# A change to a kernel

A Trainium2 kernel in raw Bass. Each change is traced through the code before it is run; then its result is given, and at the end why.

## The inputs

From the reference program:

~~~python
kernel_name = 'mk_adj_resnorm_d4_adj_r2_a3e782'
~~~

The reference program's inputs, by name, type and shape:

~~~text
x: float32 [64, 128, 128]
adj: float32 [128, 128]
L0_gnn_W1: float32 [256, 128]
L0_gnn_b1: float32 [256]
L0_gnn_g1: float32 [256]
L0_gnn_be1: float32 [256]
L0_gnn_W2: float32 [128, 256]
L0_gnn_b2: float32 [128]
L0_gnn_g2: float32 [128]
L0_gnn_be2: float32 [128]
L1_gnn_W1: float32 [128, 128]
L1_gnn_b1: float32 [128]
L1_gnn_W2: float32 [128, 128]
L1_gnn_b2: float32 [128]
L2_gnn_W_lin: float32 [128, 128]
L2_gnn_W_val: float32 [128, 128]
L2_gnn_a: float32 [4, 32]
L2_gnn_W_out: float32 [128, 128]
L2_gnn_src: int32 [256]
L2_gnn_dst: int32 [256]
L3_gnn_Wg0: float32 [128, 128]
L3_gnn_bg0: float32 [128]
L3_gnn_Wg1: float32 [128, 128]
L3_gnn_bg1: float32 [128]
L3_gnn_Wih: float32 [4, 512, 128]
L3_gnn_Whh: float32 [4, 512, 128]
L3_gnn_bih: float32 [4, 512]
L3_gnn_bhh: float32 [4, 512]
~~~

## The kernel

This version passes the check below. Parts that the changes do not touch are left out, as marked.

~~~python
from contextlib import ExitStack
import numpy as np
import concourse.bass as bass
from concourse import mybir
from concourse.alu_op_type import AluOpType as ALU
FP = mybir.dt.float32
ACT = mybir.ActivationFunctionType
AX = mybir.AxisListType
B, N, D = 64, 128, 128
HID = 256
E = 256
HEADS = 4
DH = D // HEADS
SKIPS = 4
TPG = 4
GW = TPG * D
G = B // TPG
NC0 = HID // 128
EPS = 1e-5
SLOPE = 0.2
COLS = ["b1a", "b1b", "g1a", "g1b", "be1a", "be1b", "b2", "g2", "be2", "l1b1", "l1b2", "bg0", "bg1", "att"]
COL = {name: k for k, name in enumerate(COLS)}
BIH = len(COLS)
BHH = BIH + 4 * SKIPS
NCOL = BHH + 4 * SKIPS
MATS = ["w1a", "w1b", "w2a", "w2b", "l1w1", "l1w2", "wlin", "wval", "wout", "wg0", "wg1"]
MAT = {name: k * 128 for k, name in enumerate(MATS)}
PROBES = 15
PASSES = 3
MID = N // 2
ROUNDS = 2
CUT = 16
DEFLATE = 2.0 * np.sqrt(2.0) / (8.0 * 2.0 ** -24)
TINY = 1e-30
FAR = 1e30
FIRST = 8
SECOND = FIRST + 3 * G + 3
TURN = SECOND + 2 * G + 2
assert TURN + G < N - 2
UNIT_B = {1: 4, 2: 8, 3: 8, 4: 16}
GATE_FN = [ACT.Sigmoid, ACT.Sigmoid, ACT.Tanh, ACT.Sigmoid]
def steps(eng, step, lag):
    head = lag + 2 + lag % 2
    for s in range(head):
        step(s, s % 2)
    with eng.Fori(head, G - 1, 2) as s:
        step(s, 0)
        step(s + 1, 1)
    for s in range(G, G + lag):
        step(s, s % 2)
def on(s, lag):
    return not isinstance(s, int) or 0 <= s - lag < G
def since(g, n):
    return not isinstance(g, int) or g >= n
def build(nc, x, adj, adj_t, cols, mats, wih, whh, edges, out, stop=99):
    ctx = ExitStack()
    with ctx:
        def sb(name, *shape, dt=FP):
            return ctx.enter_context(nc.sbuf_tensor(name, [N, *shape], dt))
        def sem(name):
            return ctx.enter_context(nc.semaphore(name))
        bank = [ctx.enter_context(nc.psum_tensor(f"bank{k}", [128, 512], FP)) for k in range(8)]
        X = sb("X", B * D)
        H = sb("H", NC0 * B * N)
        V2 = H[:, 0:B * D]
        HT = H[:, B * D:2 * B * D]
        OT = sb("OT", B * N)
# ... lines 68 to 75 left out
        ident = identw[:, 1:N + 1]
# ... lines 77 to 85 left out
        A = sb("A", N)
        QT = sb("QT", N)
        VB = sb("VB", N)
        VV = [VB, sb("VC", N)]
        WW = sb("WW", N)
        rowb = sb("rowb", N)
        WB = sb("WB", N)
        scr = sb("scr", N)
        scr2 = sb("scr2", N)
        diag = sb("diag", N)
        off = sb("off", N + 1)
# ... lines 97 to 106 left out
        Z = sb("Z", N)
        gam = sb("gam", N)
        sg = sb("sg", 96)
        ZT = sb("ZT", N)
        U = sb("U", N)
        UT = sb("UT", N)
        buf = [[sb(f"buf{k}{h}", GW) for h in range(2)] for k in range(3)]
        feed = [sb(f"feed{h}", GW) for h in range(2)]
        wide = [sb(f"wide{h}", 2 * GW) for h in range(2)]
        st0 = sb("st0", NC0, G, 6)
        st1 = sb("st1", G, 6)
# ... lines 118 to 131 left out
        both = sb("both", E)
# ... lines 133 to 137 left out
        far_b = sb("far_b", E)
        a_blk = sb("a_blk", HEADS)
        le, pr, scf, scb = [OT[:, k * 2 * E:(k + 1) * 2 * E].rearrange("p (c e) -> p c e", c=2) for k in range(4)]
        logit, attn = [OT[:, k * 2 * E:(k + 1) * 2 * E].rearrange("p (c e) -> p c e", c=2) for k in (4, 5)]
        bsum = sb("bsum", 4 * SKIPS)
        gate = [OT[:, h * 4 * GW:(h + 1) * 4 * GW].rearrange("p (g c) -> p g c", g=4) for h in range(2)]
        cell = [OT[:, (8 + h) * GW:(9 + h) * GW] for h in range(2)]
        tcel = [OT[:, (10 + h) * GW:(11 + h) * GW] for h in range(2)]
        hprev = [OT[:, (12 + h) * GW:(13 + h) * GW] for h in range(2)]
        fc = [OT[:, (14 + h) * GW:(15 + h) * GW] for h in range(2)]
        s_adj, s_x, s_store = sem("adj_in"), sem("x_in"), sem("stored")
        s_mat, s_w = sem("matrices_in"), sem("lstm_edges_in")
        s_const = sem("constants_built")
        s_vec = sem("vector_done")
        s_sq, s_sqr = sem("sqrt_asked"), sem("sqrt_done")
        s_pe, s_ask = sem("tensor_done"), sem("tensor_asked")
        s_row, s_rowc = sem("a_updated"), sem("row_copied")
        s_spread = sem("row_spread")
        s_xturn, s_xcol, s_t, s_flag = sem("x_turned"), sem("x_column_ready"), sem("t_ready"), sem("flags_ready")
        s_xrow, s_prow, s_wcol = sem("x_row_ready"), sem("p_row_ready"), sem("p_column_ready")
        s_vcol, s_vq, s_qt = sem("vcol_ready"), sem("v_qt_done"), sem("qt_updated")
        s_act, s_acta = sem("act_done"), sem("act_asked")
        def stage_sems(prefix, names):
            return {n: sem(f"{prefix}_{n}") for n in names.split()}
        a0 = stage_sems("l0a", "agg agg_copied hid hid_copied")
        c0 = stage_sems("l0c", "relu mm copied")
        d0 = stage_sems("l0d", "affine tr added")
        f1 = stage_sems("l1", "normed fed agg agg_copied hid hid_relu val val_copied res added")
        g2 = stage_sems("l2a", "normed fed tr tr_copied proj q_copied v_copied gath gath_copied lrelu logit logit_copied")
        h2 = stage_sems("l2b", "vals weighted agg agg_copied res added")
        k3 = stage_sems("l3a", "normed fed agg agg_copied lin lin_biased lin_relu agg2 agg2_copied lin2 lin2_biased lin2_relu")
        m3 = stage_sems("lstm", "gates gates_read cell tanh_cell h prod")
        o3 = stage_sems("out", "fed tr added normed")
        block = ctx.enter_context(nc.Block())
        def tile(t, g, k):
            return t[:, bass.ds(g * GW + k * D, D)]
        def group(t, g):
            return t[:, bass.ds(g * GW, GW)]
        def m(name):
            return mat[:, MAT[name]:MAT[name] + 128]
        def c(name):
            return col[:, COL[name]:COL[name] + 1]
        def sc(j):
            return sm[:, j:j + 1]
        RS, CS, DG, T0, DEG, DEG1, DC, DC1, POS, POS1, _, _, SQ, SQ1, DI, DI1, NT, NT1 = range(18)
        SIG, NRM2, SGN, LIVE, DEN, NEGC, PCOL, KDOT, VCOL, WCOL, NV, NW, TWOS = range(20, 33)
        NCV1, BETA, XCOL = range(33, 36)
        DEAD = 47
        LO, HI, STEP, LAM, CNT, GAMR, N2, MX, LABS, LMAX, ROWS = range(36, 47)
        LSTM, done = [], 0
        for w in range(1, SKIPS + 1):
            pairs = B // UNIT_B[w] // 2
            LSTM.append((w, UNIT_B[w], pairs, done))
            done += pairs * 2 * w
        def win(w, b0, i):
            n = N // w
            return HT.rearrange("p (b t) -> p b t", t=N)[:, bass.ds(b0, UNIT_B[w]), i:i + (n - 1) * w + 1:w]
        def cut(t, w):
            n = UNIT_B[w] * (N // w)
            return t[:, 0:n].rearrange("p (b v) -> p b v", b=UNIT_B[w])
        @block.sync
        def _(sp):
            sp.dma_start(adj_sb[:, :], adj).then_inc(s_adj, 16)
            sp.dma_start(adjT_sb[:, :], adj_t).then_inc(s_adj, 16)
            sp.dma_start(col[:, :], cols).then_inc(s_mat, 16)
            sp.dma_start(mat[:, :], mats).then_inc(s_mat, 16)
            for k in range(4):
                b0, b1 = k * B // 4, (k + 1) * B // 4
                sp.dma_start(X[:, b0 * D:b1 * D].rearrange("p (b d) -> p b d", d=D),
                             x[b0:b1].rearrange("b n d -> n b d")).then_inc(s_x, 16)
            sp.dma_start(edge_i[:, :], edges).then_inc(s_w, 16)
            sp.dma_start(wih_sb[:, :, :], wih).then_inc(s_w, 16)
# ... lines 210 to 216 left out
        def _(pool):
# ... lines 218 to 222 left out
            gp.affine_select(out=identw[:, :], in_=identw[:, :], compare_op=ALU.not_equal, fill=1.0, base=1,
                             pattern=[[-1, N + 2]], channel_multiplier=1).then_inc(s_const, 1)
            gp.affine_select(out=head_mask[:, :], in_=head_mask[:, :], compare_op=ALU.is_ge, fill=0.0, base=0,
                             pattern=[[-DH, HEADS]], channel_multiplier=1).then_inc(s_const, 1)
            pool.wait_ge(s_const, 5)
# ... lines 228 to 237 left out
            def feeder(src, ready, fed, used):
                def step(s, par):
                    if on(s, 0):
                        g = s
                        if ready is not None:
                            pool.wait_ge(ready, g + 1)
                        if since(g, 2):
                            pool.wait_ge(used, g - 1)
                        gp.tensor_copy(feed[par][:, :], group(src, g)).then_inc(fed, 1)
                steps(pool, step, 0)
            for k in range(N - 2):
                pool.wait_ge(s_sq, k + 2)
                gp.tensor_scalar(lives[:, k + 1:k + 2], sc(SIG), TINY, None, ALU.is_gt)
                gp.tensor_scalar(sc(DEAD), sc(SIG), TINY, FAR, ALU.is_le, ALU.mult).then_inc(s_flag, 1)
            if stop > 0:
                feeder(X, f1["normed"], f1["fed"], f1["agg"])
# ... lines 254 to 262 left out
        CONSTS = 10
        @block.vector
        def _(dve):
# ... lines 266 to 268 left out
            def did(ins):
                n[0] += 1
                ins.then_inc(s_vec, 1)
                return n[0]
            def link(ins):
                dve.wait_ge(s_vec, did(ins))
            def from_pe():
                pes[0] += 1
                dve.wait_ge(s_pe, pes[0])
            def from_sqrt():
                sqs[0] += 1
                dve.wait_ge(s_sqr, sqs[0])
            def from_act():
                acts[0] += 1
                dve.wait_ge(s_act, acts[0])
            def absolute(o, i):
                return v.scalar_tensor_tensor(out=o, in0=i, scalar=-1.0, in1=i, op0=ALU.mult, op1=ALU.max)
            def dot(o, a, b, tmp):
                return v.scalar_tensor_tensor(out=tmp, in0=a, scalar=1.0, in1=b, op0=ALU.mult, op1=ALU.mult,
                                              accum_out=o)
            def axpy(o, a, s, b):
                return v.scalar_tensor_tensor(out=o, in0=a, scalar=s, in1=b, op0=ALU.mult, op1=ALU.add)
            dve.wait_ge(s_adj, 32)
# ... lines 292 to 300 left out
            did(v.tensor_scalar(sm[:, POS:POS + 2], sm[:, DEG:DEG + 2], 0.0, None, ALU.is_gt))
            v.tensor_scalar(sm[:, DC:DC + 2], sm[:, DEG:DEG + 2], TINY, None, ALU.max).then_inc(s_sq, 1)
            from_sqrt()
            link(v.reciprocal(sm[:, DI:DI + 2], sm[:, SQ:SQ + 2]))
# ... lines 305 to 308 left out
            link(v.tensor_tensor(sm[:, DI:DI + 2], sm[:, DI:DI + 2], sm[:, POS:POS + 2], ALU.mult))
            v.tensor_copy(QT[:, :], ident).then_inc(s_ask, 1)
            link(v.tensor_tensor(scr[:, :], adj_sb[:, :], adjT_sb[:, :], ALU.add))
            link(v.tensor_scalar(A[:, :], ident, sc(DEG), None, ALU.mult))
# ... lines 313 to 317 left out
            v.scalar_tensor_tensor(out=A[:, :], in0=A[:, :], scalar=sc(DI), in1=bank[0][:, 0:N],
                                   op0=ALU.mult, op1=ALU.mult).then_inc(s_row, 1)
            def need(count):
                dve.wait_ge(s_vec, count)
            def finish_batch(stats, k, gamma, beta, width):
                for j, st in enumerate(stats):
                    link(v.bn_aggr(bnp[:, 8 + 2 * j:10 + 2 * j], st))
                mv = bnp[:, 8:8 + 2 * width].rearrange("p (j t) -> p j t", t=2)
                v.tensor_scalar(bnp[:, 12:12 + width], mv[:, :, 1], EPS, None, ALU.add).then_inc(s_acta, 1)
                from_act()
                link(v.reciprocal(bnp[:, 12:12 + width], bnp[:, 14:14 + width]))
                link(v.tensor_tensor(bnp[:, k:k + width], gamma, bnp[:, 12:12 + width], ALU.mult))
                link(v.tensor_tensor(bnp[:, 12:12 + width], mv[:, :, 0], bnp[:, k:k + width], ALU.mult))
                v.tensor_tensor(bnp[:, k + width:k + 2 * width], beta, bnp[:, 12:12 + width],
                                ALU.subtract).then_inc(s_acta, 1)
            def l0_first(k):
                if k == FIRST:
                    dve.wait_ge(s_mat, 2 * 16)
                s = k - FIRST - 2
                if 0 <= s < 3 * G and s % 3:
                    g, j = s // 3, s % 3 - 1
                    dve.wait_ge(a0["hid_copied"], 2 * g + j + 1)
                    did(v.bn_stats(st0[:, j, g, :], H[:, g * GW + j * B * N:g * GW + j * B * N + GW]))
                if s == 3 * G - 1:
                    need(n[0])
                    finish_batch([st0[:, j, :, :].rearrange("p g t -> p (g t)") for j in range(NC0)], 0,
                                 col[:, COL["g1a"]:COL["g1a"] + 2], col[:, COL["be1a"]:COL["be1a"] + 2], 2)
                s = k - SECOND - 3
                if 0 <= s < 2 * G and s % 2 == 0:
                    g = s // 2
                    dve.wait_ge(c0["copied"], g + 1)
                    did(v.bn_stats(st1[:, g, :], OT[:, g * GW:(g + 1) * GW]))
                    if g == G - 1:
                        need(n[0])
                        finish_batch([st1[:, :, :].rearrange("p g t -> p (g t)")], 4, c("g2"), c("be2"), 1)
                g = k - TURN - 1
                if 0 <= g < G:
                    dve.wait_ge(d0["tr"], g + 1)
                    v.tensor_tensor(X[:, g * GW:(g + 1) * GW], bank[6 + g % 2][:, :], X[:, g * GW:(g + 1) * GW],
                                    ALU.add).then_inc(d0["added"], 1)
            def l0_second(k):
                g = k - TURN - 1
                if 0 <= g < G:
                    dve.wait_ge(d0["added"], g + 1)
                    for i in range(TPG):
                        v.bn_stats(stx[:, g * TPG + i, :], X[:, (g * TPG + i) * D:(g * TPG + i + 1) * D])
            for t in (VV[0], VV[1], WB):
                zero = did(v.memset(t[:, :], 0.0))
            need(zero)
            from_pe()
            v.tensor_copy(VV[0][:, 1:N], bank[0][:, 1:N]).then_inc(s_xrow, 1)
            dve.wait_ge(s_xrow, 1)
            sig = did(dot(sc(SIG), VV[0][:, 2:N], VV[0][:, 2:N], scr[:, 2:N]))
            need(sig)
            axpy(sc(NRM2), VV[0][:, 1:2], VV[0][:, 1:2], sc(SIG)).then_inc(s_sq, 1)
            for k in range(N - 2):
                J, J1 = slice(k + 1, N), slice(k + 2, N)
                vv, vn = VV[k % 2], VV[(k + 1) % 2]
                a1 = vv[:, k + 1:k + 2]
                need(sig)
                zero = did(v.tensor_scalar(sc(SGN), a1, 0.0, 0.5, ALU.is_ge, ALU.subtract))
                if k:
                    dve.wait_ge(s_row, k + 1)
                    did(v.memset(WB[:, k:k + 1], 0.0))
                    zero = did(v.memset(vn[:, k:k + 2], 0.0))
                l0_first(k)
                need(zero)
                from_sqrt()
                v.tensor_tensor(off[:, k + 1:k + 2], sc(TWOS), sc(SGN), ALU.mult).then_inc(s_t, 1)
                dve.wait_ge(s_t, k + 1)
                v1 = did(v.tensor_tensor(a1, off[:, k + 1:k + 2], a1, ALU.add))
                need(v1)
                den = did(axpy(sc(DEN), a1, a1, sc(SIG)))
                l0_second(k)
                from_pe()
                dve.wait_ge(s_rowc, k + 1)
                axpy(WB[:, J], rowb[:, J], off[:, k + 1:k + 2], bank[1][:, J]).then_inc(s_prow, 1)
                need(den)
                dve.wait_ge(s_flag, k + 1)
                den = did(v.tensor_scalar(sc(DEN), sc(DEN), sc(DEAD), -0.5, ALU.max, ALU.mult))
                dve.wait_ge(s_prow, k + 1)
                kdot = did(dot(sc(KDOT), vv[:, J], WB[:, J], scr[:, J]))
                need(den)
                negc = did(v.reciprocal(sc(NEGC), sc(DEN)))
                need(negc)
                kap = did(v.tensor_tensor(sc(KDOT), sc(KDOT), sc(NEGC), ALU.mult))
                ncv = did(v.tensor_tensor(sc(NCV1), a1, sc(NEGC), ALU.mult))
                beta = did(v.tensor_tensor(sc(BETA), WB[:, k + 1:k + 2], sc(NEGC), ALU.mult))
                dve.wait_ge(s_vcol, k + 1)
                nv = did(v.tensor_tensor(sc(NV), sc(VCOL), sc(NEGC), ALU.mult))
                need(beta)
                beta = did(axpy(sc(BETA), sc(NCV1), sc(KDOT), sc(BETA)))
                if k < N - 3:
                    y = did(axpy(vn[:, J1], WB[:, J1], sc(NCV1), rowb[:, J1]))
                    b1 = vn[:, k + 2:k + 3]
                    need(y)
                    axpy(vn[:, J1], vv[:, J1], sc(BETA), vn[:, J1]).then_inc(s_xrow, 1)
                dve.wait_ge(s_wcol, k + 1)
                nw = did(v.tensor_tensor(sc(NW), bank[2][:, N + 2:N + 3], sc(NEGC), ALU.mult))
                if k < N - 3:
                    dve.wait_ge(s_xrow, k + 2)
                    sig = did(dot(sc(SIG), vn[:, k + 3:N], vn[:, k + 3:N], scr[:, k + 3:N]))
                need(nw)
                nw = did(axpy(sc(NW), sc(NV), sc(KDOT), sc(NW)))
                if k < N - 3:
                    need(sig)
                    axpy(sc(NRM2), b1, b1, sc(SIG)).then_inc(s_sq, 1)
                need(nw)
                upd = did(axpy(A[:, J], vv[:, J], sc(NW), A[:, J]))
                need(upd)
                axpy(A[:, J], WB[:, J], sc(NV), A[:, J]).then_inc(s_row, 1)
                dve.wait_ge(s_vq, k + 1)
                axpy(QT[:, :], bank[2][:, 0:N], sc(NV), QT[:, :]).then_inc(s_qt, 1)
            dve.wait_ge(s_row, N - 1)
            dve.wait_ge(s_qt, N - 2)
            v.tensor_tensor(VB[:, :], A[:, :], ident, ALU.mult)
            v.tensor_tensor(WB[:, :], A[:, :], above, ALU.mult).then_inc(s_ask, 1)
            from_pe()
            link(v.tensor_copy(diag[:, :], bank[0][:, 0:N]))
            link(v.tensor_scalar(lives[:, 1:N - 1], lives[:, 1:N - 1], -2.0, 1.0, ALU.mult, ALU.add))
            link(v.tensor_tensor(off[:, 1:N - 1], off[:, 1:N - 1], lives[:, 1:N - 1], ALU.mult))
            did(v.tensor_copy(off[:, N - 1:N], bank[0][:, 2 * N - 1:2 * N]))
            did(v.memset(off[:, 0:1], 0.0))
            link(v.memset(off[:, N:N + 1], 0.0))
            did(v.tensor_tensor(noff2[:, :], off[:, :], off[:, :], ALU.mult))
            did(absolute(scr[:, :], off[:, 0:N]))
            link(absolute(WB[:, :], off[:, 1:N + 1]))
            did(v.tensor_scalar(noff2[:, :], noff2[:, :], TINY, -1.0, ALU.max, ALU.mult))
            link(v.tensor_tensor(WB[:, :], WB[:, :], scr[:, :], ALU.add))
            did(v.tensor_tensor(VB[:, :], diag[:, :], WB[:, :], ALU.subtract))
            link(v.tensor_tensor(WB[:, :], diag[:, :], WB[:, :], ALU.add))
            did(v.tensor_reduce(sc(LO), VB[:, :], AX.X, ALU.min))
            link(v.tensor_reduce(sc(HI), WB[:, :], AX.X, ALU.max))
            link(v.tensor_tensor(sc(STEP), sc(HI), sc(LO), ALU.subtract))
            link(v.tensor_scalar(sc(STEP), sc(STEP), 1.0 / (N * PROBES + 1), None, ALU.mult))
            sh = shifted.rearrange("p (i w) -> p i w", w=PROBES)
            pv = pivots.rearrange("p (i w) -> p i w", w=PROBES)
            probe, cnt, cnt2 = sg[:, 64:64 + PROBES], sg[:, 80:80 + PROBES], sg[:, 48:48 + PROBES]
            for ps in range(PASSES):
                link(v.tensor_scalar(probe, (grid_idx if ps == 0 else probe_idx)[:, :], sc(STEP), sc(LO),
                                     ALU.mult, ALU.add))
                link(v.tensor_tensor(sh, diag[:, :].unsqueeze(2).to_broadcast([N, N, PROBES]),
                                     probe.unsqueeze(1).to_broadcast([N, N, PROBES]), ALU.subtract))
                dn = did(v.tensor_copy(pv[:, 0, :], sh[:, 0, :]))
                up = did(v.tensor_copy(pv[:, N - 1, :], sh[:, N - 1, :]))
                for i in range(1, MID + 1):
                    b = N - 1 - i
                    dve.wait_ge(s_vec, dn)
                    r_dn = did(v.reciprocal(cnt, pv[:, i - 1, :]))
                    dve.wait_ge(s_vec, up)
                    if b >= MID:
                        r_up = did(v.reciprocal(cnt2, pv[:, b + 1, :]))
                    dve.wait_ge(s_vec, r_dn)
                    dn = did(axpy(pv[:, i, :], cnt, noff2[:, i:i + 1], sh[:, i, :]))
# ... lines 472 to 478 left out
                if ps == 0:
                    link(v.tensor_tensor(sh, cnt.unsqueeze(1).to_broadcast([N, N, PROBES]),
                                         edge_idx[:, 0:N].unsqueeze(2).to_broadcast([N, N, PROBES]), ALU.is_le))
                    v.tensor_reduce(scr[:, :], sh, AX.X, ALU.add).then_inc(s_ask, 1)
                    from_pe()
                    link(axpy(sc(LO), bank[0][:, 0:1], sc(STEP), sc(LO)))
# ... lines 485 to 610 left out
            def finish_norm():
                me, mo, qe, qo = stx[:, :, 1], stx[:, :, 4], stx[:, :, 2], stx[:, :, 5]
                did(v.tensor_tensor(lnt[:, 0, :], me, mo, ALU.subtract))
                did(v.tensor_tensor(mean[:, :], me, mo, ALU.add))
                link(v.tensor_tensor(lnt[:, 1, :], qe, qo, ALU.add))
                did(v.tensor_tensor(lnt[:, 0, :], lnt[:, 0, :], lnt[:, 0, :], ALU.mult))
                did(v.tensor_scalar(mean[:, :], mean[:, :], 0.5, None, ALU.mult))
                link(v.tensor_scalar(lnt[:, 1, :], lnt[:, 1, :], 1.0 / D, EPS, ALU.mult, ALU.add))
                axpy(lnt[:, 2, :], lnt[:, 0, :], 0.25, lnt[:, 1, :]).then_inc(s_acta, 1)
                from_act()
                link(v.reciprocal(rstd[:, :], lnt[:, 3, :]))
            def normalise(g, signal):
                for k in range(TPG):
                    b = g * TPG + k
                    ins = v.tensor_scalar(tile(X, g, k), tile(X, g, k), mean[:, bass.ds(b, 1)],
                                          rstd[:, bass.ds(b, 1)], ALU.subtract, ALU.mult)
                ins.then_inc(signal, 1)
            def add_and_stats(g, src, ready, signal):
                dve.wait_ge(ready, g + 1)
                v.tensor_tensor(group(X, g), src, group(X, g), ALU.add).then_inc(signal, 1)
                dve.wait_ge(signal, g + 1)
                for k in range(TPG):
                    v.bn_stats(stx[:, bass.ds(g * TPG + k, 1), :], tile(X, g, k))
# ... lines 634 to 661 left out
            def step(s, par):
                if on(s, 0):
                    normalise(s, g2["normed"])
                if on(s, 2):
# ... lines 666 to 668 left out
                    if since(g, 2):
                        dve.wait_ge(g2["gath"], g - 1)
                    v.tensor_copy(buf[1][q][:, :], bank[1][:, :]).then_inc(g2["q_copied"], 1)
                if on(s, 3):
                    g = s - 3
                    q = (par - 3) % 2
                    dve.wait_ge(g2["gath_copied"], g + 1)
                    v.scalar_tensor_tensor(out=wide[q][:, :], in0=wide[q][:, :], scalar=SLOPE, in1=wide[q][:, :],
                                           op0=ALU.mult, op1=ALU.max).then_inc(g2["lrelu"], 1)
                if on(s, 4):
                    g = s - 4
# ... lines 680 to 695 left out
            link(v.tensor_tensor(scf[:, :, :], scf[:, :, :], scb[:, :, :], ALU.max))
            v.tensor_tensor(le[:, :, :], le[:, :, :], scf[:, :, :], ALU.subtract).then_inc(s_acta, 1)
            from_act()
            for k in range(2):
# ... lines 700 to 727 left out
            if stop <= 2:
                for g in range(G):
                    normalise(g, o3["normed"])
                return
            def biased(dst, src, bias):
                return v.tensor_tensor(dst.rearrange("p (b d) -> p b d", d=D), src.rearrange("p (b d) -> p b d", d=D),
                                       bias[:, :].unsqueeze(1).to_broadcast([N, TPG, D]), ALU.add)
            def step(s, par):
                if on(s, 0):
                    normalise(s, k3["normed"])
                if on(s, 2):
                    g = s - 2
                    dve.wait_ge(k3["lin"], g + 1)
                    if since(g, 2):
                        dve.wait_ge(k3["agg2"], g - 1)
                    biased(buf[1][par][:, :], bank[1][:, :], B0).then_inc(k3["lin_biased"], 1)
                if on(s, 4):
                    g = s - 4
# ... lines 746 to 773 left out
            def step(s, par):
                if on(s, 0):
                    add_and_stats(s, bank[par][:, :], o3["tr"], o3["added"])
# ... lines 777 to 782 left out
        def _(act):
            a = nc.scalar
            asked = [0]
            def ask():
                asked[0] += 1
                act.wait_ge(s_acta, asked[0])
            act.wait_ge(s_sq, 1)
            a.activation(sm[:, SQ:SQ + 2], sm[:, DC:DC + 2], ACT.Sqrt).then_inc(s_sqr, 1)
            def l0_norm(k):
                if k == SECOND - 2:
                    ask()
                    a.activation(bnp[:, 14:16], bnp[:, 12:14], ACT.Sqrt).then_inc(s_act, 1)
                    ask()
                if k == TURN - 1:
                    ask()
                    a.activation(bnp[:, 14:15], bnp[:, 12:13], ACT.Sqrt).then_inc(s_act, 1)
                    ask()
            def l0(k):
                s = k - FIRST - 1
                if 0 <= s < 3 * G:
                    g, j = s // 3, s % 3 - 1
                    if j < 0:
                        act.wait_ge(a0["agg"], g + 1)
                        if g:
                            act.wait_ge(a0["hid"], 2 * g)
                        a.activation(buf[0][0][:, :], bank[3][:, :], ACT.Copy).then_inc(a0["agg_copied"], 1)
                    else:
                        act.wait_ge(a0["hid"], 2 * g + j + 1)
                        a.activation(H[:, g * GW + j * B * N:g * GW + j * B * N + GW], bank[4 + j][:, :], ACT.Identity,
                                     bias=col[:, COL["b1a"] + j:COL["b1a"] + j + 1]).then_inc(a0["hid_copied"], 1)
                s = k - SECOND + 2
                if 0 <= s < 2 * G:
                    g, j = s // 2, s % 2
                    hj = H[:, g * GW + j * B * N:g * GW + j * B * N + GW]
                    a.activation(hj, hj, ACT.Relu, scale=bnp[:, j:j + 1], bias=bnp[:, 2 + j:3 + j]
                                 ).then_inc(c0["relu"], 1)
                s = k - SECOND - 2
                if 0 <= s < 2 * G and s % 2 == 0:
                    g = s // 2
                    act.wait_ge(c0["mm"], g + 1)
                    a.activation(OT[:, g * GW:(g + 1) * GW], bank[3 + g % 2][:, :], ACT.Identity, bias=c("b2")
                                 ).then_inc(c0["copied"], 1)
                g = k - TURN + 1
                if 0 <= g < G:
                    if g >= 2:
                        act.wait_ge(d0["tr"], g - 1)
                    a.activation(buf[0][g % 2][:, :], OT[:, g * GW:(g + 1) * GW], ACT.Identity, scale=bnp[:, 4:5],
                                 bias=bnp[:, 5:6]).then_inc(d0["affine"], 1)
            for k in range(N - 1):
                if k < N - 2:
                    act.wait_ge(s_xturn, k + 1)
                    a.activation(sc(XCOL), bank[1][:, 0:1], ACT.Copy).then_inc(s_xcol, 1)
                act.wait_ge(s_sq, k + 2)
                a.activation(sc(TWOS), sc(NRM2), ACT.Sqrt, scale=4.0).then_inc(s_sqr, 1)
                if k < N - 2:
                    act.wait_ge(s_spread, k + 1)
                    if k:
                        act.wait_ge(s_row, k + 1)
                    a.activation(rowb[:, k + 1:N], bank[0][:, k + 1:N], ACT.Copy).then_inc(s_rowc, 1)
                    l0_norm(k)
                    act.wait_ge(s_t, k + 1)
                    act.wait_ge(s_xcol, k + 1)
                    if k:
                        act.wait_ge(s_vq, k)
                    a.activation(sc(VCOL), ident[:, k + 1:k + 2], ACT.Identity, scale=off[:, k + 1:k + 2],
                                 bias=sc(XCOL)).then_inc(s_vcol, 1)
                    l0(k)
            ask()
            a.activation(log_adj[:, :], log_adj[:, :], ACT.Ln).then_inc(s_act, 1)
            def norm_sqrt():
                ask()
                a.activation(lnt[:, 3, :], lnt[:, 2, :], ACT.Sqrt).then_inc(s_act, 1)
            norm_sqrt()
            if stop <= 0:
                return
            def step(s, par):
                if on(s, 1):
                    g = s - 1
                    q = (par - 1) % 2
                    act.wait_ge(f1["agg"], g + 1)
                    if since(g, 2):
                        act.wait_ge(f1["hid"], g - 1)
                    a.activation(buf[0][q][:, :], bank[0][:, :], ACT.Copy).then_inc(f1["agg_copied"], 1)
                if on(s, 2):
                    g = s - 2
                    act.wait_ge(f1["hid"], g + 1)
                    if since(g, 2):
                        act.wait_ge(f1["val"], g - 1)
                    a.activation(buf[1][par][:, :], bank[2][:, :], ACT.Relu, bias=c("l1b1")
                                 ).then_inc(f1["hid_relu"], 1)
            steps(act, step, 4)
# ... lines 874 to 876 left out
            def step(s, par):
                if on(s, 1):
# ... lines 879 to 881 left out
                    if since(g, 2):
                        act.wait_ge(g2["proj"], g - 1)
                    a.activation(buf[0][q][:, :], bank[0][:, :], ACT.Copy).then_inc(g2["tr_copied"], 1)
                if on(s, 2):
                    g = s - 2
                    act.wait_ge(g2["proj"], g + 1)
                    a.activation(group(V2, g), bank[2][:, :], ACT.Copy).then_inc(g2["v_copied"], 1)
                if on(s, 3):
                    g = s - 3
# ... lines 891 to 900 left out
            def step(s, par):
                if on(s, 1):
                    g = s - 1
                    q = (par - 1) % 2
                    act.wait_ge(h2["agg"], g + 1)
                    if since(g, 2):
                        act.wait_ge(h2["res"], g - 1)
                    a.activation(buf[0][q][:, :], bank[2][:, :], ACT.Copy).then_inc(h2["agg_copied"], 1)
            steps(act, step, 2)
            norm_sqrt()
            if stop <= 2:
                return
            def step(s, par):
                if on(s, 1):
# ... lines 915 to 917 left out
                    if since(g, 2):
                        act.wait_ge(k3["lin"], g - 1)
                    a.activation(buf[0][q][:, :], bank[0][:, :], ACT.Copy).then_inc(k3["agg_copied"], 1)
                if on(s, 2):
                    g = s - 2
                    act.wait_ge(k3["lin_biased"], g + 1)
                    a.activation(buf[1][par][:, :], buf[1][par][:, :], ACT.Relu).then_inc(k3["lin_relu"], 1)
                if on(s, 3):
                    g = s - 3
                    q = (par - 3) % 2
                    act.wait_ge(k3["agg2"], g + 1)
                    if since(g, 2):
                        act.wait_ge(k3["lin2"], g - 1)
                    a.activation(buf[2][q][:, :], bank[2][:, :], ACT.Copy).then_inc(k3["agg2_copied"], 1)
                if on(s, 4):
                    g = s - 4
# ... lines 934 to 957 left out
        def _(pe):
            t = nc.tensor
            asked = [0]
            def ask():
                asked[0] += 1
                pe.wait_ge(s_ask, asked[0])
            def spread(dst, column, sel):
                return t.matmul(dst, column.to_broadcast([N, N]), sel, start=True, stop=True)
            def turn(dst, src):
                return t.transpose(dst, src, ident)
            def row_to_col(dst, rows):
                return t.transpose(dst, rows[0:1, :], ident[0:1, 0:1])
            def turn_col(dst, column):
                return t.transpose(dst, column.to_broadcast([N, N]), ident)
            ask()
            turn_col(bank[0][:, 0:N], sc(DI))
            turn_col(bank[0][:, N:2 * N], sc(DI1)).then_inc(s_pe, 1)
            def l0(k, half):
                w = slice(half * GW // 2, (half + 1) * GW // 2)
                s = k - FIRST
                if s == 0 and half == 0:
                    pe.wait_ge(s_x, 4 * 16)
                    pe.wait_ge(s_mat, 2 * 16)
                ins = done = None
                if 0 <= s < 3 * G:
                    g, j = s // 3, s % 3 - 1
                    if j < 0:
                        done = a0["agg"]
                        for i in (2 * half, 2 * half + 1):
                            b = g * TPG + i
                            ins = t.matmul(bank[3][:, i * N:(i + 1) * N], X[:, b * D:(b + 1) * D], AhT[:, :],
                                           start=True, stop=True)
                    else:
                        if half == 0:
                            pe.wait_ge(a0["agg_copied"], g + 1)
                            if g:
                                pe.wait_ge(a0["hid_copied"], 2 * g - 1 + j)
                        done = a0["hid"]
                        ins = t.matmul(bank[4 + j][:, w], mat[:, j * 128:(j + 1) * 128], buf[0][0][:, w],
                                       start=True, stop=True)
                s = k - SECOND
                if 0 <= s < 2 * G:
                    g, w = s // 2, slice(s % 2 * GW // 2, (s % 2 + 1) * GW // 2)
                    if half == 0 and s % 2 == 0:
                        pe.wait_ge(c0["relu"], NC0 * (g + 1))
                        if g >= 2:
                            pe.wait_ge(c0["copied"], g - 1)
                    h0 = g * GW + half * B * N
                    ins = t.matmul(bank[3 + g % 2][:, w],
                                   mat[:, MAT["w2a"] + half * 128:MAT["w2a"] + (half + 1) * 128],
                                   H[:, h0 + w.start:h0 + w.stop], start=(half == 0), stop=(half == NC0 - 1))
                    done = c0["mm"] if s % 2 else None
                g = k - TURN
                if 0 <= g < G:
                    if half == 0:
                        pe.wait_ge(d0["affine"], g + 1)
                        if g >= 2:
                            pe.wait_ge(d0["added"], g - 1)
                    done = d0["tr"]
                    for i in (2 * half, 2 * half + 1):
                        ins = turn(bank[6 + g % 2][:, i * N:(i + 1) * N], buf[0][g % 2][:, i * N:(i + 1) * N])
                if half == 1 and done is not None:
                    ins.then_inc(done, 1)
            pe.wait_ge(s_row, 1)
            spread(bank[0][:, 1:N], identw[:, 1:2], A[:, 1:N]).then_inc(s_pe, 1)
            pe.wait_ge(s_xrow, 1)
            row_to_col(bank[1][:, 0:1], VV[0]).then_inc(s_xturn, 1)
            for k in range(N - 2):
                J = slice(k + 1, N)
                if k:
                    pe.wait_ge(s_rowc, k)
                pe.wait_ge(s_row, k + 1)
                spread(bank[0][:, J], identw[:, k + 2:k + 3], A[:, J]).then_inc(s_spread, 1)
                pe.wait_ge(s_xcol, k + 1)
                spread(bank[1][:, J], sc(XCOL), A[:, J]).then_inc(s_pe, 1)
                pe.wait_ge(s_vcol, k + 1)
                if k:
                    pe.wait_ge(s_qt, k)
                spread(bank[2][:, 0:N], sc(VCOL), QT[:, :]).then_inc(s_vq, 1)
                l0(k, 0)
                pe.wait_ge(s_prow, k + 1)
                row_to_col(bank[2][:, N + 2:N + 3], WB).then_inc(s_wcol, 1)
                if k < N - 3:
                    pe.wait_ge(s_xrow, k + 2)
                    row_to_col(bank[1][:, 0:1], VV[(k + 1) % 2]).then_inc(s_xturn, 1)
                l0(k, 1)
            pe.wait_ge(s_row, N - 1)
            ask()
            t.matmul(bank[0][:, 0:N], ones[:, :], VB[:, :], start=True, stop=True)
            t.matmul(bank[0][:, N:2 * N], ones[:, :], WB[:, :], start=True, stop=True).then_inc(s_pe, 1)
            ask()
            t.matmul(bank[0][:, 0:1], scr[:, :], ones[:, 0:1], start=True, stop=True).then_inc(s_pe, 1)
            ask()
            turn_col(bank[0][:, 0:N], sc(LABS)).then_inc(s_pe, 1)
            ask()
            turn(bank[0][:, 0:N], Z[:, :]).then_inc(s_pe, 1)
            ask()
            t.matmul(bank[0][:, 0:N], QT[:, :], ZT[:, :], start=True, stop=True)
            t.matmul(bank[0][:, N:2 * N], ZT[:, :], QT[:, :], start=True, stop=True).then_inc(s_pe, 1)
            ask()
            pe.wait_ge(s_w, 3 * 16)
# ... lines 1059 to 1061 left out
            turn_col(bank[1][:, N:2 * N], c("bg0"))
            turn_col(bank[1][:, 2 * N:3 * N], sc(RS)).then_inc(s_pe, 1)
            ask()
            for k in range(2):
                t.matmul(bank[0][:, 0:E], ef[:, k:k + 1].to_broadcast([N, N]), perm[:, k, :],
                         start=(k == 0), stop=(k == 1))
            for k in range(2):
                ins = t.matmul(bank[1][:, 0:E], ef[:, 2 + k:3 + k].to_broadcast([N, N]), perm[:, k, :],
                               start=(k == 0), stop=(k == 1))
            ins.then_inc(s_pe, 1)
            ask()
            turn(bank[1][:, 0:N], src_hot[:, 0:N])
            turn(bank[1][:, N:2 * N], src_hot[:, N:2 * N])
            t.matmul(bank[0][:, 0:E], adj_sb[:, :], src_hot[:, :], start=True, stop=True).then_inc(s_pe, 1)
            ask()
            t.matmul(bank[0][:, 0:E], ones[:, :], key_row, start=True, stop=True).then_inc(s_pe, 1)
            pe.wait_ge(s_acta, 5)
            pe.wait_ge(d0["added"], G)
            if stop <= 0:
                return
            def step(s, par):
# ... lines 1083 to 1091 left out
                if on(s, 2):
                    g = s - 2
                    pe.wait_ge(f1["agg_copied"], g + 1)
                    if since(g, 1):
                        pe.wait_ge(f1["hid_relu"], g)
                    t.matmul(bank[2][:, :], m("l1w1"), buf[0][par][:, :], start=True, stop=True).then_inc(f1["hid"], 1)
                if on(s, 3):
                    g = s - 3
# ... lines 1100 to 1107 left out
                if on(s, 4):
                    g = s - 4
                    pe.wait_ge(f1["val_copied"], g + 1)
                    if since(g, 1):
                        pe.wait_ge(f1["added"], g)
                    t.matmul(bank[6][:, :], UT[:, :], buf[2][par][:, :], start=True, stop=True).then_inc(f1["res"], 1)
            steps(pe, step, 4)
            if stop <= 1:
# ... lines 1116 to 1161 left out
            for k in range(2):
                for ch in range(2):
                    ins = turn(bank[k][:, ch * N:(ch + 1) * N], logit[:, ch, k * N:(k + 1) * N])
            ins.then_inc(s_pe, 1)
            ask()
            for ch in range(2):
                for k in range(2):
                    ins = turn(bank[2 + ch][:, k * N:(k + 1) * N], pr[:, k, ch * N:(ch + 1) * N])
            ins.then_inc(s_pe, 1)
            def step(s, par):
                if on(s, 0):
# ... lines 1173 to 1266 left out
            def step(s, par):
                if on(s, 0):
                    g = s
                    if since(g, 2):
                        pe.wait_ge(o3["added"], g - 1)
                    pe.wait_ge(o3["fed"], g + 1)
                    for k in range(TPG):
                        ins = turn(bank[par][:, k * N:(k + 1) * N], feed[par][:, k * N:(k + 1) * N])
                    ins.then_inc(o3["tr"], 1)
            steps(pe, step, 0)
def kernel(**inputs):
# ... lines 1278 to 1283 left out
    args = {k: nc.dram_tensor(k, a.shape, _mybir.dt.from_np(a.dtype), kind="ExternalInput").ap()
            for k, a in arrays.items()}
    out = nc.dram_tensor("out", (B, N, D), _mybir.dt.float32, kind="ExternalOutput").ap()
# ... lines 1287 to 1311 left out
~~~

## The check

Each version is built for the chip and then run in the instruction-level simulator with its race detector on. The run must end, and the outputs must be finite and agree with the reference within bounds. A version can fail by a data race, a semaphore race, a deadlock, NaN or inf, wrong values, a read of memory that it has not written, or a refusal by the build. The simulator fills memory that was never written with NaN and refuses most reads of bytes that still belong to an earlier tile.

## Change 1, to the kernel above

~~~diff
--- before.py
+++ after.py
@@ -153,7 +153,7 @@
         s_pe, s_ask = sem("tensor_done"), sem("tensor_asked")
         s_row, s_rowc = sem("a_updated"), sem("row_copied")
         s_spread = sem("row_spread")
-        s_xturn, s_xcol, s_t, s_flag = sem("x_turned"), sem("x_column_ready"), sem("t_ready"), sem("flags_ready")
+        s_xturn, s_flag = sem("x_turned"), sem("flags_ready")
         s_xrow, s_prow, s_wcol = sem("x_row_ready"), sem("p_row_ready"), sem("p_column_ready")
         s_vcol, s_vq, s_qt = sem("vcol_ready"), sem("v_qt_done"), sem("qt_updated")
         s_act, s_acta = sem("act_done"), sem("act_asked")
@@ -181,7 +181,7 @@
             return sm[:, j:j + 1]
         RS, CS, DG, T0, DEG, DEG1, DC, DC1, POS, POS1, _, _, SQ, SQ1, DI, DI1, NT, NT1 = range(18)
         SIG, NRM2, SGN, LIVE, DEN, NEGC, PCOL, KDOT, VCOL, WCOL, NV, NW, TWOS = range(20, 33)
-        NCV1, BETA, XCOL = range(33, 36)
+        NCV1, BETA = range(33, 35)
         DEAD = 47
         LO, HI, STEP, LAM, CNT, GAMR, N2, MX, LABS, LMAX, ROWS = range(36, 47)
         LSTM, done = [], 0
@@ -368,66 +368,71 @@
             v.tensor_copy(VV[0][:, 1:N], bank[0][:, 1:N]).then_inc(s_xrow, 1)
             dve.wait_ge(s_xrow, 1)
             sig = did(dot(sc(SIG), VV[0][:, 2:N], VV[0][:, 2:N], scr[:, 2:N]))
+            did(v.tensor_scalar(sc(SGN), VV[0][:, 1:2], 0.0, 0.5, ALU.is_ge, ALU.subtract))
             need(sig)
             axpy(sc(NRM2), VV[0][:, 1:2], VV[0][:, 1:2], sc(SIG)).then_inc(s_sq, 1)
             for k in range(N - 2):
                 J, J1 = slice(k + 1, N), slice(k + 2, N)
                 vv, vn = VV[k % 2], VV[(k + 1) % 2]
-                a1 = vv[:, k + 1:k + 2]
-                need(sig)
-                zero = did(v.tensor_scalar(sc(SGN), a1, 0.0, 0.5, ALU.is_ge, ALU.subtract))
+                a1, b1 = vv[:, k + 1:k + 2], vn[:, k + 2:k + 3]
                 if k:
                     dve.wait_ge(s_row, k + 1)
                     did(v.memset(WB[:, k:k + 1], 0.0))
-                    zero = did(v.memset(vn[:, k:k + 2], 0.0))
-                l0_first(k)
-                need(zero)
+                    did(v.memset(vn[:, k:k + 2], 0.0))
+                need(n[0])
                 from_sqrt()
-                v.tensor_tensor(off[:, k + 1:k + 2], sc(TWOS), sc(SGN), ALU.mult).then_inc(s_t, 1)
-                dve.wait_ge(s_t, k + 1)
+                t = did(v.tensor_tensor(off[:, k + 1:k + 2], sc(TWOS), sc(SGN), ALU.mult))
+                need(t)
+                dve.wait_ge(s_xturn, k + 1)
+                if k:
+                    dve.wait_ge(s_vq, k)
+                axpy(sc(VCOL), ident[:, k + 1:k + 2], off[:, k + 1:k + 2], bank[1][:, 0:1]).then_inc(s_vcol, 1)
                 v1 = did(v.tensor_tensor(a1, off[:, k + 1:k + 2], a1, ALU.add))
+                if k:
+                    axpy(QT[:, :], bank[2][:, 0:N], sc(NV), QT[:, :]).then_inc(s_qt, 1)
                 need(v1)
                 den = did(axpy(sc(DEN), a1, a1, sc(SIG)))
+                l0_first(k)
+                need(den)
+                dve.wait_ge(s_flag, k + 1)
+                need(did(v.tensor_scalar(sc(DEN), sc(DEN), sc(DEAD), -0.5, ALU.max, ALU.mult)))
+                need(did(v.reciprocal(sc(NEGC), sc(DEN))))
+                ncv = did(v.tensor_tensor(sc(NCV1), a1, sc(NEGC), ALU.mult))
+                dve.wait_ge(s_vcol, k + 1)
+                if k:
+                    dve.wait_ge(s_qt, k)
+                nv = did(v.tensor_tensor(sc(NV), sc(VCOL), sc(NEGC), ALU.mult))
                 l0_second(k)
                 from_pe()
-                dve.wait_ge(s_rowc, k + 1)
-                axpy(WB[:, J], rowb[:, J], off[:, k + 1:k + 2], bank[1][:, J]).then_inc(s_prow, 1)
-                need(den)
-                dve.wait_ge(s_flag, k + 1)
-                den = did(v.tensor_scalar(sc(DEN), sc(DEN), sc(DEAD), -0.5, ALU.max, ALU.mult))
-                dve.wait_ge(s_prow, k + 1)
-                kdot = did(dot(sc(KDOT), vv[:, J], WB[:, J], scr[:, J]))
-                need(den)
-                negc = did(v.reciprocal(sc(NEGC), sc(DEN)))
-                need(negc)
+                kdot = did(dot(sc(KDOT), vv[:, J], bank[1][:, J], scr[:, J]))
+                beta = did(v.tensor_tensor(sc(BETA), bank[1][:, k + 1:k + 2], sc(NEGC), ALU.mult))
+                if k < N - 3:
+                    need(ncv)
+                    dve.wait_ge(s_rowc, k + 1)
+                    y = did(axpy(vn[:, J1], bank[1][:, J1], sc(NCV1), rowb[:, J1]))
+                need(beta)
                 kap = did(v.tensor_tensor(sc(KDOT), sc(KDOT), sc(NEGC), ALU.mult))
-                ncv = did(v.tensor_tensor(sc(NCV1), a1, sc(NEGC), ALU.mult))
-                beta = did(v.tensor_tensor(sc(BETA), WB[:, k + 1:k + 2], sc(NEGC), ALU.mult))
-                dve.wait_ge(s_vcol, k + 1)
-                nv = did(v.tensor_tensor(sc(NV), sc(VCOL), sc(NEGC), ALU.mult))
-                need(beta)
-                beta = did(axpy(sc(BETA), sc(NCV1), sc(KDOT), sc(BETA)))
-                if k < N - 3:
-                    y = did(axpy(vn[:, J1], WB[:, J1], sc(NCV1), rowb[:, J1]))
-                    b1 = vn[:, k + 2:k + 3]
-                    need(y)
-                    axpy(vn[:, J1], vv[:, J1], sc(BETA), vn[:, J1]).then_inc(s_xrow, 1)
                 dve.wait_ge(s_wcol, k + 1)
                 nw = did(v.tensor_tensor(sc(NW), bank[2][:, N + 2:N + 3], sc(NEGC), ALU.mult))
+                need(kap)
+                beta = did(axpy(sc(BETA), sc(NCV1), sc(KDOT), sc(BETA)))
+                need(nw)
+                nw = did(axpy(sc(NW), sc(NV), sc(KDOT), sc(NW)))
+                if k < N - 3:
+                    need(beta)
+                    axpy(vn[:, J1], vv[:, J1], sc(BETA), vn[:, J1]).then_inc(s_xrow, 1)
+                need(nw)
+                upd = did(axpy(A[:, J], vv[:, J], sc(NW), A[:, J]))
                 if k < N - 3:
                     dve.wait_ge(s_xrow, k + 2)
                     sig = did(dot(sc(SIG), vn[:, k + 3:N], vn[:, k + 3:N], scr[:, k + 3:N]))
-                need(nw)
-                nw = did(axpy(sc(NW), sc(NV), sc(KDOT), sc(NW)))
-                if k < N - 3:
+                    did(v.tensor_scalar(sc(SGN), b1, 0.0, 0.5, ALU.is_ge, ALU.subtract))
                     need(sig)
                     axpy(sc(NRM2), b1, b1, sc(SIG)).then_inc(s_sq, 1)
-                need(nw)
-                upd = did(axpy(A[:, J], vv[:, J], sc(NW), A[:, J]))
                 need(upd)
                 axpy(A[:, J], WB[:, J], sc(NV), A[:, J]).then_inc(s_row, 1)
-                dve.wait_ge(s_vq, k + 1)
-                axpy(QT[:, :], bank[2][:, 0:N], sc(NV), QT[:, :]).then_inc(s_qt, 1)
+            dve.wait_ge(s_vq, N - 2)
+            axpy(QT[:, :], bank[2][:, 0:N], sc(NV), QT[:, :]).then_inc(s_qt, 1)
             dve.wait_ge(s_row, N - 1)
             dve.wait_ge(s_qt, N - 2)
             v.tensor_tensor(VB[:, :], A[:, :], ident, ALU.mult)
@@ -829,9 +834,6 @@
                     a.activation(buf[0][g % 2][:, :], OT[:, g * GW:(g + 1) * GW], ACT.Identity, scale=bnp[:, 4:5],
                                  bias=bnp[:, 5:6]).then_inc(d0["affine"], 1)
             for k in range(N - 1):
-                if k < N - 2:
-                    act.wait_ge(s_xturn, k + 1)
-                    a.activation(sc(XCOL), bank[1][:, 0:1], ACT.Copy).then_inc(s_xcol, 1)
                 act.wait_ge(s_sq, k + 2)
                 a.activation(sc(TWOS), sc(NRM2), ACT.Sqrt, scale=4.0).then_inc(s_sqr, 1)
                 if k < N - 2:
@@ -840,12 +842,8 @@
                         act.wait_ge(s_row, k + 1)
                     a.activation(rowb[:, k + 1:N], bank[0][:, k + 1:N], ACT.Copy).then_inc(s_rowc, 1)
                     l0_norm(k)
-                    act.wait_ge(s_t, k + 1)
-                    act.wait_ge(s_xcol, k + 1)
-                    if k:
-                        act.wait_ge(s_vq, k)
-                    a.activation(sc(VCOL), ident[:, k + 1:k + 2], ACT.Identity, scale=off[:, k + 1:k + 2],
-                                 bias=sc(XCOL)).then_inc(s_vcol, 1)
+                    act.wait_ge(s_pe, k + 3)
+                    a.activation(WB[:, k + 1:N], bank[1][:, k + 1:N], ACT.Copy).then_inc(s_prow, 1)
                     l0(k)
             ask()
             a.activation(log_adj[:, :], log_adj[:, :], ACT.Ln).then_inc(s_act, 1)
@@ -1028,9 +1026,8 @@
                     pe.wait_ge(s_rowc, k)
                 pe.wait_ge(s_row, k + 1)
                 spread(bank[0][:, J], identw[:, k + 2:k + 3], A[:, J]).then_inc(s_spread, 1)
-                pe.wait_ge(s_xcol, k + 1)
-                spread(bank[1][:, J], sc(XCOL), A[:, J]).then_inc(s_pe, 1)
                 pe.wait_ge(s_vcol, k + 1)
+                spread(bank[1][:, J], sc(VCOL), A[:, J]).then_inc(s_pe, 1)
                 if k:
                     pe.wait_ge(s_qt, k)
                 spread(bank[2][:, 0:N], sc(VCOL), QT[:, :]).then_inc(s_vq, 1)
~~~

### Trace

1. Hunks in order.
 - Semaphores `s_xcol` and `s_t` go; `XCOL` (column 35 of `sm`) goes.
 - DVE: `SGN` is computed one trip ahead. DVE now writes `VCOL` from `bank[1][:, 0:1]`. The `QT` update moves into the next trip, with one after the loop. `kdot`, `beta` and `y` read `bank[1]` instead of `WB`. `l0_first` and `l0_second` move.
 - ACT: the `XCOL` and `VCOL` activations go. A copy `WB[:, k+1:N]` from `bank[1]`, gated by `s_pe >= k+3`, now increments `s_prow`.
 - PE: `bank[1][:, J]` is spread from `VCOL` after `s_vcol`.

2. Does the algebra hold? The old `WB` was `A x + off * row`. The new matmul uses `VCOL = ident column * off + x column`, so `bank[1]` holds `A v` directly, and `WB` copies it. `NV = VCOL * NEGC` is unchanged. `y = bank[1]*NCV1 + rowb` equals the old `WB*NCV1 + rowb`. `SGN` for k+1 comes from `b1 = vn[:, k+2:k+3]`, which is the next trip's `a1`. Same values.

3. Removed names. Every printed wait on `s_t`, `s_xcol` and read of `XCOL` is in the diff and goes with its producer. Lines 485 to 610 are left out, so uses there cannot be seen.

4. Semaphore counts.
 - `s_pe`: 1 after the `DI` turns, 2 after the first row spread, then k+3 in trip k. ACT's `s_pe, k + 3` at k=0 is 3, at k=60 is 63, at k=125 is 128. These match the loop's spread.
 - `s_qt`: incremented at trips 1..125 (125 times) and once after the loop, total 126 = N-2. PE at trip k waits for k, which DVE reaches within its own trip k before it needs anything of that matmul.
 - `s_vcol`: one per trip, now from DVE. `s_prow`: one per trip, now from ACT. Each has a single producer engine.
 - `s_sq`: unchanged in number.

5. Can trip k wait in a circle? DVE waits `s_xturn >= k+1`, made at the end of PE's trip k-1, and `s_vq >= k`, then writes `VCOL`. PE spreads `bank[1]`, ACT copies it, PE passes `s_prow` and gives `s_wcol`, then DVE gives `s_xrow`. No edge returns.
 - `l0_first` at k = SECOND-2 runs `finish_batch`, whose `from_act` needs ACT's `l0_norm(k)`. ACT reaches that after `s_spread` and `s_row`, both earlier, and before its new `s_pe` wait. `s_vcol` precedes `l0_first` on DVE, so PE is not held either. At k = TURN-1 the same holds.
 - PE's `l0(k, 0)` may wait for `agg_copied` from ACT's `l0(k)`. ACT gets there after its `WB` copy, which needs only the earlier spread. No deadlock.

6. `VCOL`, `NV` and `QT` reuse. `VCOL` is overwritten in trip k after `s_vq >= k`, so both PE reads of the old column are over, and after `need(n[0])`, so the old `nv` has read it. The delayed `QT` axpy reads the old `NV`; the new `nv` waits `s_qt >= k`. PE rewrites `bank[2][:, 0:N]` only after that same `s_qt`. After the last trip `need(upd)` covers the last `NV`. Closed.

7. `WB` on ACT. ACT's write in trip k follows its `s_row >= k+1` wait; that increment sits on the DVE axpy which reads the old `WB`, itself behind `s_wcol >= k`. DVE reads the new `WB` in the last axpy of `A` behind `s_wcol >= k+1`, which PE issues after `s_prow`. DVE's memset takes column k, ACT takes k+1 onward. At k=0 the initial memset is ordered through `need(n[0])`, `s_vcol` and `s_pe`. Closed.

8. `vv`: `v1` changes `a1` in place while PE may be transposing that row; `dve.wait_ge(s_xturn, k + 1)` comes first. `vn[:, k:k+2]` is cleared after `s_row`. Both sound. `SGN` is written behind `s_xrow` and next read behind `need(n[0])`.

9. Last trip, k=125: `y` and its `s_rowc` wait are skipped. Does anything then overwrite `bank[0]` under ACT's `rowb` copy? PE's final matmuls follow `s_prow`, raised by a later ACT instruction. The Trainium skill's PSUM page calls ScalarE's queue strict FIFO, and the kernel uses one increment for two instructions of an engine (`VB` then `WB`, `s_ask`). Not the point of failure.

10. Operands. `VCOL`: `ident` in SBUF, `bank[1]` in PSUM. `kdot`: `vv` and `bank[1]`. `y`: `bank[1]` and `rowb`. At most one PSUM tensor each, and scalars are in SBUF. Legal.

11. `bank[1]`, its accesses in one trip. PE writes `[:, J]` and raises `s_pe` to k+3. Then two engines go on that one event:
 - DVE: `from_pe()`, then `dot(sc(KDOT), vv[:, J], bank[1][:, J], ...)`, the `BETA` product and the `y` axpy;
 - ACT: `act.wait_ge(s_pe, k + 3)`, then `a.activation(WB[:, k+1:N], bank[1][:, k+1:N], ACT.Copy)`.
 Is anything between them? DVE's three reads wait on `s_pe`, `n`, `s_rowc`; `s_rowc` comes from the ACT copy before the `WB` one. ACT waits on nothing DVE raises after `from_pe()`. DVE's first wait that implies `s_prow` is `s_wcol`, after all three reads. So the reads are unordered, in all 128 partitions of one bank, at every trip.

12. Does read against read matter? The Trainium skill's PSUM page says that ScalarE and VectorE reading the same bank and quadrant at once raise a collision, ScalarE-read with VectorE-read included, and colliding readers mostly get wrong data. The old code had DVE read `bank[1]` once, with ACT's `XCOL` read ordered ahead of it through `s_xcol` and PE; `WB` in SBUF served the rest. The new pair has lost that order.

13. PE's next write of `bank[1][:, 0:1]` waits for `s_prow` and `s_xrow >= k+2`, both behind all reads, so no write races there. Since both unordered accesses are reads, the values come out right if only writes are counted as conflicting.

14. Weighing: counts, waits, algebra and operand rules close. One fault remains, present from k=0: ACT's `WB` copy and DVE's `kdot`, `beta` and `y` reading `bank[1]` with no order between them. The forecast is a PSUM bank conflict, reported as a race; the doubt is whether the detector counts two reads.

Verdict before the run: it fails with a data race (chance of passing: 42 in 100).

### Result

The version failed with a data race.

~~~text
PsumBankConflict: PSUM bank conflict (core 0): DVE READ(bank1) and the earlier Activation READ(bank1) both use PSUM bank 1, partitions 0-31, and nothing orders them: the earlier instruction is Activation instruction #4 and engine DVE is only synchronized with Activation instructions through #2.
Prior Instruction I-12637 : ACT Activation wait:S[tensor_done]>=3 out=[dt.float32@WB_set+1:[[128, 128], [1, 127]]] in=[dt.float32@bank1_set+1:[[512, 128], [1, 127]], 0, 1, 0] func=ActivationFunctionType.Copy  update:S[p_row_ready]++1
Current Instruction I-697 : DVE TensorScalarPtr wait:S[tensor_done]>=3 out=[dt.float32@scr_set+1:[[128, 128], [1, 127]], dt.float32@sm_set+27:[[64, 128], [1, 1]]] in=[dt.float32@VB_set+1:[[128, 128], [1, 127]], 1, dt.float32@bank1_set+1:[[512, 128], [1, 127]]] op0=AluOpType.mult reverse0=False op1=AluOpType.mult reverse1=False apply_transpose=False is_tensor_scalar_addr=False is_scalar_tensor_tensor=True is_tensor_tensor_scan=False negate_second_output=False  update:S[vector_done]++1
~~~

## Trying a fix

Steps 11 and 12 found it. The message pairs Activation's `WB` copy (I-12637) with DVE's `kdot` dot (I-697), both waiting `tensor_done` >= 3, the k=0 value, on bank 1. DVE knows Activation only through #2; the copy is #4. DVE must wait for `s_prow` before its three reads.

~~~diff
--- before.py
+++ after.py
@@ -405,4 +405,5 @@
                 l0_second(k)
                 from_pe()
+                dve.wait_ge(s_prow, k + 1)
                 kdot = did(dot(sc(KDOT), vv[:, J], bank[1][:, J], scr[:, J]))
                 beta = did(v.tensor_tensor(sc(BETA), bank[1][:, k + 1:k + 2], sc(NEGC), ALU.mult))
~~~

`s_prow` reaches k+1 when ACT's copy completes, so `kdot`, `beta` and `y` all follow it, and PE rewrites `bank[1]` only behind `s_xrow`. ACT's copy needs `s_pe` and, before it, `l0_norm(k)`, whose requests DVE raises in `l0_first`, ahead of the new wait, so no circle forms. Each next `s_prow` increment follows DVE's next `s_vcol`. The remaining doubt is a second fault in the reordered `SGN`, `NV` or `QT` code that the first one hid. Chance of passing: 88 in 100.

The patched version passed the check.

The run confirms that with `dve.wait_ge(s_prow, k + 1)` the two readers no longer clash and that no second fault shows in the simulator; the patched version was not run on a chip. The patch cures the fault and gives up the overlap of ACT's `WB` copy with DVE's `kdot`, `beta` and `y`. "DVE must wait for `s_prow`" is too strong: ACT could instead wait for DVE's reads.

## Why change 1 failed

The rule, from the Trainium skill's PSUM page, is that two engines on one bank and quadrant need an order, reads against reads included. Before the change, ACT's `XCOL` read came ahead of PE's spread through `s_xcol`, and only DVE read that spread.

A chip would be harmed whenever the reads overlap: the page measures ScalarE-read with VectorE-read as a collision with mostly wrong data. This kernel was not run on a chip.

The trace in hindsight. The forecast before the first run was right. Step 11 decided it, and step 12 supplied the read-against-read rule; both hold. Step 13 is loose: in the failing version `s_prow` is behind ACT's read alone, and it is `s_xrow >= k+2` that is behind all the reads. Recounted: `s_qt` gets 125 increments in the loop plus 1, which is 126; `s_pe` is 128 at k=125; `finish_batch` falls at SECOND-2 and TURN-1, where ACT's `l0_norm` answers it.

The failing run settles the doubt left by steps 13 and 14: the detector does count two reads. Step 3 left lines 485 to 610 open; the patched version builds and passes with them as they are, and no second fault was named.

To carry over. When a change makes VectorE read a PSUM bank directly while ScalarE copies the same bank after the same TensorE event, look for an order between the two readers, direct or through other engines: accesses of two engines to one bank and quadrant that nothing orders are a conflict, read against read included.
